# A change to a kernel

A Trainium2 kernel in raw Bass. Each change is traced through the code before it is run; then its result is given, and at the end why.

## The inputs

From the reference program:

~~~python
kernel_name = 'mk_seq_postln_d2_jaxref_r8_927d2f'
~~~

The reference program's inputs, by name, type and shape:

~~~text
L0_attn_x: float32 [4, 512, 256]
L0_attn_wq: float32 [256, 2048]
L0_attn_w_down: float32 [256, 128]
L0_attn_w_up: float32 [128, 4096]
L0_attn_wo: float32 [2048, 256]
L0_ffn_W_router: float32 [256, 8]
L0_ffn_W_gate: float32 [256, 688]
L0_ffn_W_up: float32 [256, 688]
L0_ffn_W_down: float32 [688, 256]
L0_ffn_sA_gate: float32 [256, 8]
L0_ffn_sB_gate: float32 [8, 688]
L0_ffn_sA_up: float32 [256, 8]
L0_ffn_sB_up: float32 [8, 688]
L0_ffn_sA_down: float32 [688, 8]
L0_ffn_sB_down: float32 [8, 256]
L0_ffn_A_gate: float32 [8, 256, 8]
L0_ffn_B_gate: float32 [8, 8, 688]
L0_ffn_A_up: float32 [8, 256, 8]
L0_ffn_B_up: float32 [8, 8, 688]
L0_ffn_A_down: float32 [8, 688, 8]
L0_ffn_B_down: float32 [8, 8, 256]
L0_ffn_expert_bias: float32 [8]
L1_attn_Wq: float32 [256, 2048]
L1_attn_Wk: float32 [256, 2048]
L1_attn_Wv: float32 [256, 2048]
L1_attn_Wo: float32 [2048, 256]
L1_attn_bo: float32 [256]
L1_ffn_gate_w: float32 [64, 256]
L1_ffn_w_gate: float32 [64, 256, 176]
L1_ffn_w_up: float32 [64, 256, 176]
L1_ffn_w_down: float32 [64, 176, 256]
L1_ffn_sw_gate: float32 [256, 352]
L1_ffn_sw_up: float32 [256, 352]
L1_ffn_sw_down: float32 [352, 256]
~~~

## The kernel

This version passes the check below. Parts that the changes do not touch are left out, as marked.

~~~python
from contextlib import ExitStack
import numpy as np
import concourse.bass as bass
from concourse import mybir
ALU = mybir.AluOpType
ACT = mybir.ActivationFunctionType
AX_X = mybir.AxisListType.X
F32 = mybir.dt.float32
F32R = mybir.dt.float32r
BF16 = mybir.dt.bfloat16
U32 = mybir.dt.uint32
P = 128
BATCH, T, D = 4, 512, 256
TOK = BATCH * T
TILES = TOK // P
TPB = T // P
KD = D // P
HEADS, DH = 16, 128
PAIRS = HEADS // 2
STEPS = 2 * BATCH
# ... lines 21 to 40 left out
MASKED = -1.0e30
ROPE_BASE = 10000.0
HALVES = ((0, 0), (0, 1), (1, 0))
def program(nc, io, out):
    ctx = ExitStack()
    with ctx:
        def sem(name):
            return ctx.enter_context(nc.semaphore(name))
        def wait_past(engine, signal, count):
            if not (isinstance(count, int) and count <= 0):
                engine.wait_ge(signal, count)
        ps = ctx.enter_context(nc.psum_tensor("ps", [P, 8, 512], F32))
        BS, BA, BW, BO = 0, 2, 4, 7
# ... lines 54 to 67 left out
        causal = place("causal", 74, [P, T], BF16)
# ... lines 69 to 75 left out
        U_low = place("U_low", 89, [P, HEADS, D], F32R)
        U_high = place("U_high", 174, [P, HEADS, D], F32R)
# ... lines 78 to 80 left out
        nm = place("nm", 153.25, [P, 2, TPB])
# ... lines 82 to 93 left out
        oT_high = place("oT_high", 172, [P, T], F32R)
        oT_low = place("oT_low", 197, [P, T], F32R)
# ... lines 96 to 100 left out
        dn_high = [place(f"dn_high{j}", at, [M0, FT0 // 2, D + NL], F32R) for j, at in enumerate((198.6875, 150))]
# ... lines 102 to 105 left out
        x1T = [[place(f"x1T{i}{h}", at + 4 * h, [P, KD, T], F32R) for h in range(2)] for i, at in enumerate((60, 102))]
# ... lines 107 to 110 left out
        hid_high = [place(f"hid_high{j}", at, [M0, 2, T], F32R) for j, at in enumerate((170, 186, 154))]
# ... lines 112 to 141 left out
        wk3_later = [place(f"wk3_later{h}", at, [P, CHUNKS - 1, KD, CH], F32R) for h, at in enumerate((190, 98))]
        x2T = [[place(f"x2T{b}{h}", at + 4 * h, [P, KD, T], F32R) for h in range(2)] for b, at in enumerate((60, 20, 28, 36))]
# ... lines 144 to 158 left out
        x3T = [[place(f"x3T{i}{h}", a, [P, KD, T], F32R) for h, a in enumerate(at)]
               for i, at in enumerate(((100, 117), (109, 113), (32, 36), (48, 52)))]
        rows = [place(f"rows{i}", at, [P, TPB, ROW]) for i, at in enumerate((61, 56, 104, 40))]
# ... lines 162 to 184 left out
        onehot = [place(f"onehot{h}", at, [P, TOK], F32R) for h, at in enumerate((32, 76))]
# ... lines 186 to 206 left out
        eg = [place(f"eg{i}", at, [P, 4, 2, 2, I1]) for i, at in enumerate(EXPERTS_AT)]
        ed = [place(f"ed{i}", at + 11, [IH, 4, 2, D]) for i, at in enumerate(EXPERTS_AT)]
# ... lines 209 to 221 left out
        olo_ready, olo_first = x_turned, KD * BATCH
# ... lines 223 to 227 left out
        scores_ready, negmax_ready, probs_ready = sem("scores_ready"), sem("negmax_ready"), sem("probs_ready")
        scores_seen = sem("scores_seen")
# ... lines 230 to 233 left out
        out_ready, acc_added, rinv_ready = sem("out_ready"), sem("acc_added"), sem("rinv_ready")
# ... lines 235 to 274 left out
        e_loaded_first = (16, 16, 16, 16, 32, 64)
        rows_stored = [sem("rows_stored"), rope_loaded, la_loaded, dn_loaded]
        rows_stored_first = (0, 16, 16 * 8, 16 * 13)
        dchain = sem("dchain")
        var_ready, rstd_ready = sem("var_ready"), sem("rstd_ready")
        x1_ready, x1_turned, x1hi_ready, x1lo_ready = sem("x1_ready"), sem("x1_turned"), sem("x1hi_ready"), sem("x1lo_ready")
        logits_ready, sig_ready, xa_ready, xa_turned = sem("logits_ready"), sem("sig_ready"), sem("xa_ready"), sem("xa_turned")
        xahi_ready, xalo_ready = sem("xahi_ready"), sem("xalo_ready")
        gate_ready, gated_ready, hid_ready = sem("gate_ready"), sem("gated_ready"), sem("hid_ready")
        down_ready, ha_ready, ha_turned, haT_ready, ffn_ready = (
            sem("down_ready"), sem("ha_ready"), sem("ha_turned"), sem("haT_ready"), sem("ffn_ready"))
        ffn_added = sem("ffn_added")
        hidhi_ready, hidhi_first = pt_copied, 4 * STEPS * PAIRS
        hidlo_ready, hidlo_first = ptlo_ready, 3 * STEPS * PAIRS
        x2_ready, x2hi_ready, x2lo_ready = sem("x2_ready"), sem("x2hi_ready"), sem("x2lo_ready")
        LOOK = 4
        PROJECTIONS = STEPS * PAIRS
        x_dram = io["L0_attn_x"].rearrange("b (i p) d -> b p i d", p=P)
        out_dram = out.rearrange("b (i p) d -> b p i d", p=P)
        wq_dram = io["L0_attn_wq"].rearrange("(k p) n -> p k n", p=P)
        wup_dram = io["L0_attn_w_up"].rearrange("p (h w d) -> p h w d", w=2, d=DH)
        wo_dram = io["L0_attn_wo"].rearrange("(h p) n -> p h n", p=DH)
        def gate_banks(b, m):
            return (5, 6) if m != 1 else (4, 7) if b < 2 else (2, 7)
        def x3_bank(b, k):
            return (1, 5)[k] if b < 2 else k
        def gate_buffer(b, m):
            return gated4[1 if b < 2 and m == 1 else 0]
        def shared_bank(b, h):
            return 7 if h else 4 if b < 2 else 2
        SCATTERED = GROUPS - 2
        last_banks = ((5, 6), (0, 1), (3, 4), (2, 7))
        down_dram = io["L1_ffn_w_down"].rearrange("x (p k) n -> p x (k n)", k=2)
        def wait_rows(engine, b):
            engine.wait_ge(rows_stored[b], rows_stored_first[b] + (48 if b == 0 else 32))
        def wait_gathered(engine, quarters):
            for q in quarters:
                engine.wait_ge(gathered[q], 16 * (GROUPS // 4))
        w0_pieces = [([h[:, k, w, :] for h in gu], gu_in[:, k, w, :]) for k in range(KD) for w in range(2)]
        w0_pieces.insert(2, ([h[:] for h in la], la_in[:]))
        w0_pieces.append(([h[:] for h in lb], lb_in[:]))
        w0_hi_at = {4: (0, 1), 5: (2, 3, 4), 6: (5,)}
        w0_lo_at = {5: (0, 1), 6: (2,), 7: (3, 4, 5)}
        def x1_bank(b):
            return 4 if b else BA
        def logits_bank(b):
# ... lines 321 to 326 stand in the diff
            for b in range(BATCH):
                sp.dma_start(acc[:, b * TPB:(b + 1) * TPB, :], x_dram[b]).then_inc(x_in[b], 16)
            def load_pair(g):
                wait_past(sp, wq_lo, g)
                sp.dma_start(wq_in[:], wq_dram[:, :, bass.ds(g * (2 * DH), 2 * DH)]).then_inc(wq_loaded, 16)
                wait_past(sp, wk_lo, g)
                sp.dma_start(wk_in[:].rearrange("p (h d) -> p h d", h=2),
                             wup_dram[:, bass.ds(g * 2, 2), 0, :]).then_inc(wk_loaded, 16)
            load_pair(0)
            sp.dma_start(rope[:], io["rope"].rearrange("w p t -> p w t")).then_inc(rope_loaded, 16)
            sp.dma_start(wv[:], wup_dram[:, :, 1, :]).then_inc(wvo_loaded, 16)
            sp.dma_start(wo[:], wo_dram).then_inc(wvo_loaded, 16)
            with sp.Fori(1, PAIRS) as g:
                load_pair(g)
            sp.wait_ge(out_ready, 2 * STEPS * (PAIRS - 2))
            for w, name in enumerate(("gate", "up")):
                sp.dma_start(gu_in[:, :, w, :], io["L0_ffn_W_" + name].rearrange("(k p) n -> p k n", p=P)).then_inc(gu_loaded, 16)
            def load_small():
                for w, name in enumerate(("gate", "up")):
                    sp.dma_start(lb_in[0:R0, w, :], io["L0_ffn_sB_" + name]).then_inc(lb_loaded, 16)
                    sp.dma_start(lb_in[R0:NL, w, :], io["L0_ffn_B_" + name].rearrange("e r n -> (e r) n")).then_inc(lb_loaded, 16)
                sp.dma_start(la_in[:, :, 0:E0], io["L0_ffn_W_router"].rearrange("(k p) n -> p k n", p=P)).then_inc(la_loaded, 16)
                for w, name in enumerate(("gate", "up")):
                    at = E0 + w * NL
                    sp.dma_start(la_in[:, :, at:at + R0], io["L0_ffn_sA_" + name].rearrange("(k p) n -> p k n", p=P)).then_inc(la_loaded, 16)
                    for k in range(KD):
                        sp.dma_start(la_in[:, k, at + R0:at + NL].rearrange("p (e r) -> p e r", r=R0),
                                     io["L0_ffn_A_" + name].rearrange("e (k p) r -> k p e r", p=P)[k]).then_inc(la_loaded, 16)
            for lo, hi, size in ((0, 4, 115), (4, 6, 114)):
                inner = slice(F0S[lo][0], F0S[hi - 1][0] + size)
                sp.dma_start(dn[0:size, lo:hi, 0:D],
                             io["L0_ffn_W_down"][inner, :].rearrange("(i p) n -> p i n", p=size)).then_inc(dn_loaded, 16)
                sp.dma_start(dn[0:size, lo:hi, D:D + R0],
                             io["L0_ffn_sA_down"][inner, :].rearrange("(i p) n -> p i n", p=size)).then_inc(dn_loaded, 16)
                for i in range(lo, hi):
                    sp.dma_start(dn[0:size, i, D + R0:D + NL].rearrange("p (e r) -> p e r", r=R0),
                                 io["L0_ffn_A_down"][:, F0S[i][0]:F0S[i][0] + size, :].rearrange("e p r -> p e r")).then_inc(dn_loaded, 16)
            sp.dma_start(ebias[:], io["L0_ffn_expert_bias"].rearrange("(a e) -> a e", a=1).broadcast_to([P, E0])).then_inc(la_loaded, 16)
            w3 = {n: io["L1_attn_W" + n].rearrange("(k p) n -> p k n", p=P) for n in "qkv"}
            wo3_dram = io["L1_attn_Wo"].rearrange("(j p) n -> p j n", p=P)
            sp.wait_ge(roped, 4 * STEPS * PAIRS)
            load_small()
            sp.dma_start(bo_sb[:], io["L1_attn_bo"].rearrange("(a e) -> a e", a=1).broadcast_to([P, D])).then_inc(dn_loaded, 16)
            sp.wait_ge(acc_added, 4 * STEPS * PAIRS)
            sp.dma_start(ldn[0:R0, :], io["L0_ffn_sB_down"]).then_inc(dn_loaded, 16)
            sp.dma_start(ldn[R0:NL, :], io["L0_ffn_B_down"].rearrange("e r n -> (e r) n")).then_inc(dn_loaded, 16)
            def load_chunk(c):
                cols = bass.ds(c * CH, CH)
# ... lines 375 to 380 left out
                sp.dma_start(wo3_in[:], wo3_dram[:, bass.ds(c * PPC, PPC), :]).then_inc(wo3_loaded, 16)
                wait_past(sp, wk3_ready, c)
                sp.dma_start(wk3_in[:], w3["k"][:, :, cols]).then_inc(wk3_loaded, 16)
            def load_key_sums(n, half):
                sp.wait_ge(ks_stored, 16 * n + 16)
                if not (isinstance(n, int) and n < 2):
# ... lines 387 to 401 left out
            for w, name in enumerate(("gate", "up")):
# ... lines 403 to 407 left out
            def load_hidden(s):
                i = s % RING
                for w, name in enumerate(("gate", "up")):
# ... lines 411 to 451 left out
        def _(pool):
            nc.gpsimd.memset(ident[:], 0.0).then_inc(zeroed, 1)
            nc.gpsimd.memset(causal[:], 0.0).then_inc(zeroed, 1)
# ... lines 455 to 461 left out
            nc.gpsimd.affine_select(out=causal[:, T - P:T], in_=causal[:, T - P:T], compare_op=ALU.is_ge, fill=MASKED, base=0,
                                    pattern=[[-1, P]], channel_multiplier=1).then_inc(consts_ready, 1)
            def rotate(dst, b, idx, parity, scores_before):
                pool.wait_ge(products_ready, 2 * idx + 2)
                if scores_before is not None:
                    pool.wait_ge(scores_ready, scores_before)
                byc, bys = prod[parity]
                for h in range(2):
# ... lines 470 to 472 left out
                    nc.gpsimd.tensor_tensor(dst[64:128, h, b, :], bys[r, 0, :], byc[r, 1, :],
                                            ALU.add).then_inc(roped, 1)
# ... lines 475 to 477 left out
            def u_rest(j, turned):
                pool.wait_ge(roped, 4 * turned)
                pool.wait_ge(uhi_ready, uhi_first + j + 1)
                nc.gpsimd.tensor_tensor(U_low[:, 2 * j:2 * j + 2, :], U[:, 2 * j:2 * j + 2, :],
                                        U_high[:, 2 * j:2 * j + 2, :].bitcast(F32), ALU.subtract).then_inc(ulo_ready, 1)
# ... lines 483 to 487 left out
            def pair(g, first, last):
                for n in range(STEPS - LOOK if last else STEPS):
                    b = (n + LOOK) // 2 % BATCH
                    if last and n == 2:
                        pool.wait_ge(roped, 4 * (g * STEPS + LOOK + n))
                        root(1)
                        pool.wait_ge(rstd_ready, 1)
                    before = g * (4 * STEPS) + 4 * (2 * (n // 2) - 2)
                    if first and n < STEPS - LOOK:
                        before = None
                    rotate((qT, kT)[n % 2], b, g * STEPS + (LOOK + n), n % 2, before)
# ... lines 499 to 516 left out
            pool.wait_ge(acc_added, 4 * STEPS * PAIRS)
# ... lines 518 to 533 left out
            def halve_wk3(c, between=None):
                pool.wait_ge(wk3_loaded, 16 * c + 16)
                if isinstance(c, int) and c == 0:
                    o = [w[:] for w in wk3_first]
                else:
                    o = [w[:, bass.ds(c - 1, 1), :, :].rearrange("p c k n -> p (c k) n") for w in wk3_later]
# ... lines 540 to 638 left out
            for s in range(GROUPS):
                nc.gpsimd.indirect_dma_start(out=xg[:, s, :], out_offset=None, in_=rows_dram,
                                             in_offset=bass.IndirectOffsetOnAxis(ap=gidx[:, s:s + 1], axis=0)).then_inc(gathered[s // 4], 16)
            pool.wait_ge(sidx_ready, 1)
            for s in range(SCATTERED):
# ... lines 644 to 650 left out
                nc.gpsimd.indirect_dma_start(out=sums_dram, out_offset=bass.IndirectOffsetOnAxis(ap=sidx[:, s:s + 1], axis=0),
                                             in_=xg[:, s, 0:D], in_offset=None, compute_op=ALU.add).then_inc(scattered, 16)
# ... lines 653 to 655 left out
        def _(act):
            def copy(o, i):
                return nc.scalar.activation(o, i, ACT.Copy)
            def split_wq(g):
                act.wait_ge(wq_loaded, 16 * g + 16)
                nc.scalar.activation(wq[0][:], wq_in[:], ACT.Copy, scale=SCALE).then_inc(wq_hi, 1)
# ... lines 662 to 671 left out
            def u_high(j):
                act.wait_ge(u_copied, 8 + j)
                copy(U_high[:, 2 * j:2 * j + 2, :], U[:, 2 * j:2 * j + 2, :]).then_inc(uhi_ready, 1)
# ... lines 675 to 714 left out
            def step(g, n, first, last):
                s = g * STEPS + n
                start = first and n == 0
                hh = n % 2
                def exps(i):
                    act.wait_ge(negmax_ready, 4 * s + i + 1)
# ... lines 721 to 723 left out
                    nc.scalar.activation(probs[hh][:, off:off + (i + 1) * P], ps[:, BS + i % 2, 0:(i + 1) * P], ACT.Exp,
                                         bias=nm[:, hh, i:i + 1], scale=-1.0,
                                         accum_out=rs[:, hh, i:i + 1]).then_inc(probs_ready, 1)
                exps(0)
                exps(1)
                if not start:
                    act.wait_ge(pv_done, s)
                    copy(oT_high[:], ps[:, BO, :]).then_inc(ot_copied, 1)
# ... lines 732 to 742 left out
                copy(pT[:, 0, 0:2 * P], ps[:, BW + 2, 0:2 * P])
                copy(pT[:, 1, P:2 * P], ps[:, BW + 2, 2 * P:3 * P]).then_inc(pt_copied, 1)
                act.wait_ge(transposed, 3 * s + 2)
                copy(pT[:, :, 2 * P:3 * P], ps[:, BW, 0:3 * P].rearrange("p (k q) -> p k q", q=P)).then_inc(pt_copied, 1)
                act.wait_ge(transposed, 3 * s + 3)
                copy(pT[:, :, 3 * P:4 * P], ps[:, BW + 1, 0:3 * P].rearrange("p (k q) -> p k q", q=P)).then_inc(pt_copied, 1)
                copy(pT_end[:], ps[:, BW + 1, 3 * P:4 * P]).then_inc(pt_copied, 1)
# ... lines 750 to 755 left out
            def pair(g, first, last):
                for n in range(STEPS):
# ... lines 758 to 778 left out
            def x2_rows(b):
                act.wait_ge(x2_ready, b * TPB + TPB)
                t = bass.ds(b * TPB, TPB)
                copy(x2[0][:, t, 0:D - 1], acc[:, t, 0:D - 1]).then_inc(x2hi_ready, 1)
            def dn_halves(j):
                act.wait_ge(dn_loaded, 13 * 16)
                if j:
                    act.wait_ge(acc_added, 4 * STEPS * PAIRS)
# ... lines 787 to 791 left out
            def ffn0(b, last):
                for m, (f, size) in enumerate(F0S):
# ... lines 794 to 816 left out
            act.wait_ge(pv_done, STEPS * PAIRS)
            copy(oT_high[:], ps[:, BO, :]).then_inc(ot_copied, 1)
# ... lines 819 to 823 left out
            def keys(n, p, bank=1):
                act.wait_ge(k_ready, 4 * n + (p + 1))
                if p == 0 and not (isinstance(n, int) and n == 0):
                    act.wait_ge(g_ready, 2 * n)
                relu(k3[0][:, p, :], ps[:, bank, :]).then_inc(khi_ready, 1)
            def grams(n, half):
                for k in (1, 0):
                    act.wait_ge(g_ready, 2 * n + (2 - k))
                    if k == 1 and not (isinstance(n, int) and n == 0):
# ... lines 833 to 838 left out
            def turned(u):
                act.wait_ge(qt_ready, u + 1)
                if not (isinstance(u, int) and u == 0):
# ... lines 842 to 900 left out
            def exps4(b):
                act.wait_ge(nmx4_ready, b + 1)
                for i in range(TPB):
                    nc.scalar.activation(e4[:, i, :], ps[:, 2, i * E1:(i + 1) * E1], ACT.Exp, bias=nmx4[:, i:i + 1],
                                         accum_out=sm4[:, i:i + 1]).then_inc(exp4, 1)
# ... lines 906 to 953 left out
            def outputs4(s):
# ... lines 955 to 963 left out
                nc.scalar.activation(y_in[s % 2][:], ps[:, 3, 0:D], ACT.Copy, scale=wslot[:, s:s + 1]).then_inc(y_scaled, 1)
# ... lines 965 to 985 left out
            for b in range(BATCH - 1):
                act.wait_ge(shift_ready, b + 1)
                for t in range(b * TPB, b * TPB + TPB):
                    nc.scalar.activation(fin[:, t, :], fin[:, t, :], ACT.Identity, bias=shift16[:, t:t + 1],
                                         scale=rstd16[:, t:t + 1]).then_inc(out_done, 1)
        @block.vector
        def _(dve):
# ... lines 993 to 1001 left out
            def o_rest(s):
                dve.wait_ge(ot_copied, s + 1)
                rest(oT_low[:], ps[:, BO, :], oT_high[:]).then_inc(olo_ready, 1)
            def products(idx, parity, early, between=None):
# ... lines 1006 to 1008 left out
                for w in range(2):
                    if w and between is not None:
# ... lines 1011 to 1014 left out
                for k in range(KD):
                    dve.wait_ge(xhi_ready, 2 * b + k + 1)
                    rest(xT[1][:, k, b * T:(b + 1) * T], ps[:, 2 * b + k, :],
                         xT[0][:, k, b * T:(b + 1) * T]).then_inc(xlo_ready, 1)
            def c_rests(b):
                dve.wait_ge(chi_ready, b + 1)
                rest(cT[1][:, b * T:(b + 1) * T], ps[:, b, :], cT[0][:, b * T:(b + 1) * T]).then_inc(clo_ready, 1)
            x_rests(0)
            dve.wait_ge(wd_hi, 1)
            rest(wd[1][:], wd_in[:], wd[0][:]).then_inc(wd_lo, 1)
            x_rests(1)
            x_rests(2)
            c_rests(0)
            x_rests(3)
            for b in range(1, BATCH):
                c_rests(b)
            split_wq(0)
            split_wk(0)
            for b in range(BATCH):
                dve.wait_ge(ctok_ready, b + 1)
                rest(c_tok[1][:, b, :, :], ps[:, 4 + b, 0:(TPB - 1) * P].rearrange("p (i l) -> p i l", i=TPB - 1),
                     c_tok[0][:, b, :, :]).then_inc(clo_ready, 1)
            dve.wait_ge(rope_loaded, 16)
            dve.wait_ge(consts_ready, 5)
            for idx in range(LOOK - 1):
                products(idx, idx % 2, idx < 2)
            done = [0, 0]
            def link(ins):
                done[1] += 1
                return ins.then_inc(dchain, 1)
            def settle():
                dve.wait_ge(dchain, done[0] + done[1])
            def settle_by_memset():
                settle()
                nc.vector.memset(scratch[:], 0.0)
            def tiles(b):
                return [acc[:, bass.ds(b * TPB + i, 1), :] for i in range(TPB)]
            def statistics(tiles, n):
                nc.vector.memset(scratch[:], 0.0)
                for i, a in enumerate(tiles):
                    link(nc.vector.bn_stats(stat[:, i, :], a))
                settle_by_memset()
                for i in range(len(tiles)):
                    link(nc.vector.bn_aggr(meanvar[:, i, :], stat[:, i, :]))
                settle()
# ... lines 1060 to 1082 stand in the diff
                nc.vector.reciprocal(rinv[:, hh, :], rs[:, hh, :]).then_inc(rinv_ready, 1)
                dve.wait_ge(pt_copied, 4 * s + 1)
                rest(pT_low[:, 0, 0:2 * P], ps[:, BW + 2, 0:2 * P], pT[:, 0, 0:2 * P])
                rest(pT_low[:, 1, P:2 * P], ps[:, BW + 2, 2 * P:3 * P], pT[:, 1, P:2 * P]).then_inc(ptlo_ready, 1)
                for i in (2, 3):
# ... lines 1088 to 1093 stand in the diff
                    split_wk(g + 1)
                if last:
                    if n == 2:
                        dve.wait_ge(acc_added, 4 * s)
                        statistics(tiles(0), None)
                    if n == 3:
                        dve.wait_ge(rstd_ready, 1)
                        for i, a in enumerate(tiles(0)):
                            nc.vector.tensor_scalar(a, a, meanvar[:, i, 0:1], rstd[:, i:i + 1],
                                                    ALU.subtract, ALU.mult).then_inc(x1_ready, 1)
                    if n == 6:
                        x1_rests(0)
                    if n in w0_lo_at:
                        for m in w0_lo_at[n]:
                            halves, whole = w0_pieces[m]
                            dve.wait_ge(w0_hi, w0_first + m + 1)
                            rest(halves[1], whole, halves[0]).then_inc(w0_lo, 1)
            def x1_rests(b):
                for k in range(KD):
                    dve.wait_ge(x1hi_ready, b * KD + (k + 1))
                    rest(x1T[b % 2][1][:, k, :], ps[:, x1_bank(b) + k, :], x1T[b % 2][0][:, k, :]).then_inc(x1lo_ready, 1)
# ... lines 1115 to 1131 stand in the diff
            pair(PAIRS - 1, False, True)
            def norm1(b):
                statistics(tiles(b), 2 * b)
                dve.wait_ge(x1_turned, 2 * b)
                for i, a in enumerate(tiles(b)):
                    nc.vector.tensor_scalar(x1s[:, i, :], a, meanvar[:, i, 0:1], rstd[:, i:i + 1],
                                            ALU.subtract, ALU.mult).then_inc(x1_ready, 1)
                for i, a in enumerate(tiles(b)):
                    link(nc.vector.tensor_scalar(a, a, meanvar[:, i, 0:1], rstd[:, i:i + 1], ALU.subtract, ALU.mult))
            def route0(b):
                bank = logits_bank(b)
                dve.wait_ge(sig_ready, b + 1)
                link(nc.vector.tensor_tensor(biased[:], sig[:], ebias[:].rearrange("p (a e) -> p a e", a=1).broadcast_to([P, TPB, E0]),
                                             ALU.add))
                settle_by_memset()
                for i in range(TPB):
                    link(nc.vector.max(top8[:, i, :], biased[:, i, :]))
                settle_by_memset()
                for i in range(TPB):
                    link(nc.vector.max_index(topi[:, i, :], top8[:, i, :], biased[:, i, :]))
                settle()
                link(nc.vector.tensor_copy(topf[:], topi[:]))
                settle()
                for n, o in enumerate((one0, one1)):
                    link(nc.vector.tensor_tensor(o[:], iota8[:, 0:E0].rearrange("p (a e) -> p a e", a=1).broadcast_to([P, TPB, E0]),
                                                 topf[:, :, n:n + 1].broadcast_to([P, TPB, E0]), ALU.is_equal))
                settle()
                link(nc.vector.tensor_tensor(one0[:], one0[:], one1[:], ALU.add))
                settle()
                link(nc.vector.tensor_tensor(picked[:], one0[:], sig[:], ALU.mult))
                settle()
                link(nc.vector.tensor_reduce(den[:], picked[:], AX_X, ALU.add))
                settle()
                link(nc.vector.tensor_scalar(den[:], den[:], 1e-8, float(R0), ALU.add, ALU.mult))
                settle()
                link(nc.vector.reciprocal(den[:], den[:]))
                settle()
                link(nc.vector.tensor_tensor(wnext[:, :, 1:1 + E0], picked[:],
                                             den[:].rearrange("p (i a) -> p i a", a=1).broadcast_to([P, TPB, E0]), ALU.mult))
                settle()
                for i in range(TPB):
                    w = wnext[:, i:i + 1, :].rearrange("p a (e r) -> p a e r", r=1).broadcast_to([P, 2, 1 + E0, R0])
                    nc.vector.tensor_tensor(
                        xa[:, i, :].rearrange("p (w e r) -> p w e r", w=2, r=R0),
                        ps[:, bank + i // 2, (i % 2) * NA + E0:(i % 2 + 1) * NA].rearrange("p (w e r) -> p w e r", w=2, r=R0),
# ... lines 1177 to 1187 left out
            def norm2(b):
                for i, a in enumerate(tiles(b)):
                    nc.vector.tensor_scalar(a, a, meanvar[:, i, 0:1], rstd[:, i:i + 1],
                                            ALU.subtract, ALU.mult).then_inc(x2_ready, 1)
            def add_bias(b):
                dve.wait_ge(x2lo_ready, b + 1)
                r = acc[:, b * TPB:(b + 1) * TPB, :]
                return nc.vector.tensor_tensor(r, r, bo_sb[:].rearrange("p (a n) -> p a n", a=1).broadcast_to([P, TPB, D]), ALU.add)
# ... lines 1196 to 1206 left out
            def ffn0(b, last):
                for m, (f, size) in enumerate(F0S):
                    dve.wait_ge(gated_ready, b * FT0 + (m + 1))
                    if m == 0 and not (isinstance(b, int) and b == 0):
# ... lines 1211 to 1245 left out
                for i, a in enumerate(tiles(b)):
                    dve.wait_ge(ffn_ready, b * TPB + (i + 1))
                    nc.vector.tensor_tensor(a, a, ps[:, i:i + 1, 0:D], ALU.add).then_inc(ffn_added, 1)
# ... lines 1249 to 1256 left out
            o_rest(STEPS * PAIRS - 1)
            add(STEPS * PAIRS - 1, STEPS - 1)
            xa_rests(0)
            dve.wait_ge(acc_added, 4 * STEPS * PAIRS)
# ... lines 1261 to 1271 left out
            def add3(u, tile):
                a = acc[:, tile, :]
                dve.wait_ge(out3_ready, u + 1)
                nc.vector.tensor_tensor(a, a, ps[:, 6 + tile % 2, 0:D], ALU.add).then_inc(added3, 1)
            def statistics16(b, source, between=None):
                for t in range(b * TPB, b * TPB + TPB):
                    if between is not None and t == b * TPB + TPB // 2:
# ... lines 1279 to 1285 left out
                nc.vector.tensor_scalar(vareps16[:, at], meanvar16[:, at, 1], EPS, None, ALU.add).then_inc(var_ready, 1)
# ... lines 1287 to 1300 left out
            def chunk3(c, first, last):
                for b in range(BATCH):
                    n = c * BATCH + b
                    for i in range(TPB):
# ... lines 1305 to 1334 left out
                        nc.vector.tensor_reduce(nrm[:], qk[:].rearrange("p (h e) -> p h e", e=64), AX_X, ALU.add).then_inc(norm_ready, 1)
# ... lines 1336 to 1414 left out
            def take_slots():
                dve.wait_ge(slots_turned, 1)
                nc.vector.tensor_scalar(idxf[:], ps[:, 3, 2 * P:2 * P + GROUPS], -1.0, float(TOK), ALU.mult, ALU.add).then_inc(idx_ready, 1)
# ... lines 1418 to 1462 left out
            def scatter_rows():
# ... lines 1464 to 1466 left out
                for o in range(2):
                    link(nc.vector.tensor_scalar(spare[:, o:GROUPS:2], idxf[:, o:GROUPS:2], -1.0, lane[:, o:o + 1], ALU.mult, ALU.add))
# ... lines 1469 to 1471 left out
                nc.vector.tensor_tensor(sidx[:], spare[:], idxf[:], ALU.add).then_inc(sidx_ready, 1)
            def weigh(q):
# ... lines 1474 to 1479 left out
                nc.vector.tensor_reduce(wslot[:, 4 * q:4 * q + 4], wtmp[:, 4 * q:4 * q + 4, :], AX_X, ALU.add).then_inc(wslot_ready, 1)
# ... lines 1481 to 1504 left out
            for s in range(GROUPS):
# ... lines 1506 to 1516 left out
                if s == 12:
                    dve.wait_ge(consts4, 10)
                    dve.wait_ge(down4, 2 * BATCH)
                    link(nc.vector.tensor_scalar(spare[:, 0:2], idxf[:, SCATTERED:GROUPS], float(-(TOK // 2)), None, ALU.add))
                if s in (12, 13):
                    h = s - 12
                    settle()
                    for half, index in enumerate((idxf[:, s + 2:s + 3], spare[:, h:h + 1])):
                        nc.vector.tensor_scalar(onehot[h][:, half * (TOK // 2):(half + 1) * (TOK // 2)], tokens[:], index, None,
                                                ALU.is_equal).then_inc(onehot_ready, 1)
            def add_sums(b):
                dve.wait_ge(sums_loaded[b], sums_loaded_first[b] + 16)
                dve.wait_ge(y_summed, SCATTERED // 2 + b + 1)
                for j, bank in enumerate(last_banks[b]):
                    t = b * TPB + 2 * j
                    link(nc.vector.tensor_tensor(fin[:, t:t + 2, :], fin[:, t:t + 2, :],
                                                 ps[:, bank, :].rearrange("p (i n) -> p i n", i=2), ALU.add))
                settle()
            def first_sums():
                dve.wait_ge(y_summed, SCATTERED // 2 + 1)
                for j, bank in enumerate(last_banks[0]):
                    t = 2 * j
                    link(nc.vector.tensor_tensor(acc[:, t:t + 2, :], acc[:, t:t + 2, :],
                                                 ps[:, bank, :].rearrange("p (i n) -> p i n", i=2), ALU.add))
                settle()
            def add_first_sums():
                dve.wait_ge(sums_loaded[0], sums_loaded_first[0] + 16)
                link(nc.vector.tensor_tensor(fin[:, 0:TPB, :], fin[:, 0:TPB, :], acc[:, 0:TPB, :], ALU.add))
# ... lines 1545 to 1564 left out
        def _(pe):
            def mm3(o, lhs, rhs, start, stop):
                for j, (a, c) in enumerate(HALVES):
# ... lines 1568 to 1598 left out
                    t0 = b * T + i * P
                    for h in range(2):
                        last = pe.matmul(ps[:, 4 + b, i * P:(i + 1) * P], cT[h][:, t0:t0 + P], identr[:],
                                         start=h == 0, stop=h == 1)
                last.then_inc(c_turned, 1)
            def project(which, b, idx, g):
                if not (isinstance(idx, int) and idx == 0):
                    pe.wait_ge(products_ready, 2 * idx)
                pe.wait_ge(wq_lo if which == 0 else wk_lo, g + 1)
                t = slice(b * T, (b + 1) * T)
                for half in range(2):
                    o = ps[:, BA + half, :]
                    if which == 0:
                        for k in range(KD):
                            last = mm3(o, lambda a: wq[a][:, k, half:2 * DH:2], lambda c: xT[c][:, k, t], k == 0, k == KD - 1)
                    else:
                        last = mm3(o, lambda a: wk[a][:, half:2 * DH:2], lambda c: cT[c][:, t], True, True)
                last.then_inc(proj_ready, 1)
            def turn_wv():
                pe.wait_ge(wvo_loaded, 32)
                for j in range(4):
                    if j == 2:
                        pe.wait_ge(ctok_ready, 4)
                        pe.wait_ge(clo_ready, BATCH + 4)
                    for i in range(4):
                        last = pe.transpose(ps[:, (0, 1, 4, 5)[j], i * P:(i + 1) * P], wv[:, 4 * j + i, :], ident[:])
                    last.then_inc(wv_turned, 1)
            def multiply_wv_wo(j):
                pe.wait_ge(wvT_ready, max(j // 2 + 1, (1, 1, 1, 2, 3, 4, 1, 1)[j]))
                if j >= 6:
                    pe.wait_ge(u_copied, j - 5)
                for i in range(2):
                    last = pe.matmul(ps[:, (6, 7, 0, 1, 4, 5, 6, 7)[j], i * D:(i + 1) * D], wvT[:, 2 * j + i, :],
                                     wo[:, 2 * j + i, :], start=True, stop=True)
                last.then_inc(u_ready, 1)
            project(0, 0, 0, 0)
            turn_wv()
            multiply_wv_wo(0)
            for idx in range(1, LOOK):
                project(idx % 2, idx // 2, idx, 0)
                for j in range(3 * idx - 2, min(3 * idx + 1, 8)):
                    multiply_wv_wo(j)
            pe.wait_ge(u_copied, 4)
            def pv_and(s, n):
# ... lines 1643 to 1649 stand in the diff
                                  start=k == 0 and h == 0, stop=False)
                pe.wait_ge(pt_copied, 4 * s + 4)
                pe.matmul(ps[:, BO, 3 * P:T], c_end[:, b, :], pT_end[:], start=False, stop=False)
                pe.wait_ge(ptlo_ready, 3 * s + 3)
                for k in range(TPB - 1):
                    last = pe.matmul(ps[:, BO, k * P:T], c_tok[0][:, b, k, :], pT_low[:, k, k * P:T],
                                     start=False, stop=k == TPB - 2)
# ... lines 1657 to 1674 stand in the diff
                    pe.wait_ge(xalo_ready, b * 2)
                rows_in = x1s if b else acc
                for k in range(KD):
                    for i in range(TPB):
                        last = pe.transpose(ps[:, x1_bank(b) + k, i * P:(i + 1) * P], rows_in[:, i, k * P:(k + 1) * P], ident[:])
                    last.then_inc(x1_turned, 1)
            def step(g, n, first, last_pair):
                s = g * STEPS + n
                b, hh = n // 2, n % 2
                before = (s - 1, g if n else g - 1, (n - 1) % STEPS)
                def scores(i):
                    if not (first and n == 0 and i < 2):
                        pe.wait_ge(probs_ready, 4 * s + i - 1)
                    bank = BS + i % 2
                    pe.matmul(ps[:, bank, 0:(i + 1) * P], qT[:, hh, b, i * P:(i + 1) * P], kT[:, hh, b, 0:(i + 1) * P],
                              start=True, stop=True).then_inc(scores_ready, 1)
                pe.wait_ge(roped, g * (4 * STEPS) + 4 * (2 * b + 2))
                scores(0)
                scores(1)
                if not (first and n == 0):
                    pv_and(before[0], before[2])
                scores(2)
                scores(3)
                if first and n == 1:
                    pe.wait_ge(ulo_ready, ulo_first + 1)
                if not (first and n == 0):
                    project_out(*before)
                if n + LOOK < STEPS or not last_pair:
                    project((n + LOOK) % 2, (n + LOOK) // 2 % BATCH, s + LOOK, g if n + LOOK < STEPS else g + 1)
                if n == 6 and last_pair:
                    pe.wait_ge(products_ready, 2 * PROJECTIONS)
                    turn_x1(0)
                for i in range(TPB):
                    pe.wait_ge(probs_ready, 4 * s + i + 1)
                    if first and n == 0 and i == 0:
                        pe.wait_ge(u_copied, 8)
# ... lines 1711 to 1718 stand in the diff
                        off = P * (i * (i + 1) // 2 + k)
                        last = pe.transpose(ps[:, bank, at * P:(at + 1) * P], probs[hh][:, off:off + P], ident[:])
                    if i:
                        last.then_inc(transposed, 1)
            def pair(g, first, last):
                for n in range(STEPS):
                    step(g, n, first, last)
            pair(0, True, False)
            pe.wait_ge(ulo_ready, ulo_first + HEADS // 2)
            with pe.Fori(1, PAIRS - 1) as g:
                pair(g, False, False)
            pair(PAIRS - 1, False, True)
            def first_products(b):
                pe.wait_ge(x1lo_ready, b * KD + KD)
                if b:
                    pe.wait_ge(xa_ready, b * TPB)
                for i in range(TPB):
                    for k in range(KD):
                        last = mm3(ps[:, logits_bank(b) + i // 2, (i % 2) * NA:(i % 2 + 1) * NA],
                                   lambda a: x1T[b % 2][a][:, k, i * P:(i + 1) * P], lambda c: la[c][:, k, :], k == 0, k == KD - 1)
                last.then_inc(logits_ready, 1)
            def turn_xa(b):
                pe.wait_ge(xa_ready, b * TPB + TPB)
                pe.wait_ge(x1lo_ready, b * KD + KD)
                for w in range(2):
                    for i in range(TPB):
                        last = pe.transpose(ps[0:NL, xa_bank(b) + w, i * P:(i + 1) * P], xa[:, i, w * NL:(w + 1) * NL], ident[:])
                    last.then_inc(xa_turned, 1)
            def turn_x2(b, bank):
                pe.wait_ge(x2_ready, b * TPB + TPB)
                for k in range(KD):
                    for i in range(TPB):
                        last = pe.transpose(ps[:, bank + k, i * P:(i + 1) * P],
                                            acc[:, b * TPB + i, k * P:(k + 1) * P], ident[:])
                    last.then_inc(x2_turned, 1)
            def base_products(b, m, w):
                f, size = F0S[m]
                for k in range(KD):
                    mm3(ps[0:size, 2 * w + m % 2, :], lambda a: gu[a][:, k, w, f:f + size],
                        lambda c: x1T[b % 2][c][:, k, :], k == 0, False)
            def ffn0(b, first, last_one):
                def base(m, w):
                    base_products(b, m, w)
                def lora(m, w):
# ... lines 1763 to 1794 left out
                for i in range(TPB):
# ... lines 1796 to 1799 left out
                    for m, (f, size) in enumerate(F0S):
# ... lines 1801 to 1805 left out
                    for m, (f, size) in enumerate(F0S):
# ... lines 1807 to 1816 left out
                for i in range(TPB):
                    pe.matmul(ps[:, i, 0:D], haT[:, i * P:(i + 1) * P], ldn[:], start=False, stop=True,
                              skip_group_check=True).then_inc(ffn_ready, 1)
            pe.wait_ge(w0_lo, w0_first + 3)
            first_products(0)
            pv_and(STEPS * PAIRS - 1, STEPS - 1)
            pe.wait_ge(w0_lo, w0_first + 5)
            base_products(0, 0, 1)
            project_out(STEPS * PAIRS - 1, PAIRS - 1, STEPS - 1)
# ... lines 1826 to 1830 left out
            def queries(u, b, i):
                if not (isinstance(u, int) and u == 0):
# ... lines 1833 to 1837 left out
            def keys(n, c, b, p, bank=1):
                if not (isinstance(n, int) and n == 0):
                    pe.wait_ge(klo_ready, 4 * n + p)
                t = slice(p * P, p * P + P)
                at_first = isinstance(c, int) and c == 0
                for k in range(KD):
                    last = mm3(ps[:, bank, :], lambda a: x2T[b][a][:, k, t],
                               lambda h: wk3_first[h][:, k, :] if at_first else wk3_later[h][:, bass.ds(c - 1, 1), k, :],
                               k == 0, k == KD - 1)
                last.then_inc(k_ready, 1)
            def grams(n, b):
                pe.wait_ge(klo_ready, 4 * n + 4)
                for k in (1, 0):
                    if not (isinstance(n, int) and n == 0):
# ... lines 1852 to 1859 left out
            def key_values(n):
                pe.wait_ge(g_copied, 2 * n + 2)
                for p in range(PPC):
                    for k in (1, 0):
                        for h in range(2):
                            j = slice(p * P + 64 * h, p * P + 64 * h + 64)
                            last = pe.matmul(ps[64 * h:64 * h + 64, 2, j], wv3[:, k, j], g3[:, k, j],
                                             start=k == 1, stop=k == 0, skip_group_check=True)
                last.then_inc(kv_ready, 1)
            def turn(u):
                pe.wait_ge(qs_ready, u + 1)
                if not (isinstance(u, int) and u == 0):
# ... lines 1872 to 1883 left out
            def outputs(u, n, i):
# ... lines 1885 to 1887 left out
                if not (isinstance(u, int) and u < 2):
# ... lines 1889 to 1991 left out
            def turn_slots():
                pe.wait_ge(kept_ready, 1)
                pe.wait_ge(consts4, 3)
                for x in range(4):
                    last = pe.matmul(ps[32 * x:32 * x + 32, 3, 2 * P:2 * P + GROUPS], kept[:], lanes[:, x, :], start=True, stop=True,
                                     skip_group_check=True)
                last.then_inc(slots_turned, 1)
            def down4_products(b, h):
                if h == 0:
                    pe.wait_ge(hid4_ready, b * FT1 + FT1)
                for j in range(2):
                    i = 2 * h + j
                    for m, (f, size) in enumerate(F1T):
# ... lines 2005 to 2050 left out
            def gate_up(s):
# ... lines 2052 to 2054 left out
                for k in range(KD):
                    for x in range(4):
                        r = slice(32 * x, 32 * x + 32)
                        last = pe.matmul(ps[r, 1, 0:2 * I1], xsT[s % 2][:, k, r], eg[s % RING][:, x, :, k, :],
                                         start=k == 0, stop=k == KD - 1, skip_group_check=True)
# ... lines 2060 to 2066 left out
            def down(s):
# ... lines 2068 to 2070 left out
                for k in range(2):
                    for x in range(4):
                        r = slice(32 * x, 32 * x + 32)
                        last = pe.matmul(ps[r, 3, 0:D], hET[:, k, r], ed[s % RING][:, x, k, :],
                                         start=k == 0, stop=k == 1, skip_group_check=True)
# ... lines 2076 to 2097 left out
            def shared_of_second(j):
# ... lines 2099 to 2102 left out
                pe.matmul(ps[:, last_banks[1][j], :], ident[:], acc[:, t:t + 2, :].rearrange("p i n -> p (i n)"),
                          start=True, stop=True, skip_group_check=True)
# ... lines 2105 to 2124 left out
            def last_rows(b):
# ... lines 2126 to 2132 left out
                for i in range(TPB):
# ... lines 2134 to 2137 left out
                    for h in range(2):
                        for j, part in enumerate((y_in[h], y_rest[h])):
                            last = pe.matmul(o, onehot[h][:, t * P:(t + 1) * P], part[:], start=b == 0 and h == j == 0,
                                             stop=h == j == 1, skip_group_check=b == 1)
# ... lines 2142 to 2173 left out
~~~

## The check

Each version is built for the chip and then run in the instruction-level simulator with its race detector on. The run must end, and the outputs must be finite and agree with the reference within bounds. A version can fail by a data race, a semaphore race, a deadlock, NaN or inf, wrong values, a read of memory that it has not written, or a refusal by the build. The simulator fills memory that was never written with NaN and refuses most reads of bytes that still belong to an earlier tile. The race detector takes semaphore waits and drains, with what follows from them, as order. Queue order serves between TensorE's matmuls and transposes, except in the row-tile case below; on another engine it does not order a compute instruction's write after an earlier compute instruction's read, whatever the distance. It also counts as data races, when nothing orders them, two engines on one PSUM bank and 32-partition quadrant, reads included; two matmuls from different row tiles of one tiling mode into one bank and quadrant; and two Pool instructions in which different Q7 cores both read or both write the same 16 partitions, the cores being counted from each operand's start partition. A wait on an engine's compute instruction covers its earlier compute instructions. Most reads of SBUF or PSUM bytes last written under another tensor's name are refused, padding included.

## Change 1, to the kernel above

~~~diff
--- before.py
+++ after.py
@@ -321,6 +321,9 @@
             return 6 if b else 0
         def xa_bank(b):
             return 4 if b else 6
+        OUT_TILES = (2, 3, 0, 1)
+        def out_bank(i):
+            return BW if i >= 2 else BO
         block = ctx.enter_context(nc.Block())
         @block.sync
         def _(sp):
@@ -1060,23 +1063,22 @@
                 nc.vector.tensor_scalar(vareps[:], meanvar[:, :, 1], EPS, None, ALU.add).then_inc(var_ready, 1)
                 if n is not None:
                     dve.wait_ge(rstd_ready, n)
+            def top(s, hh, i):
+                dve.wait_ge(scores_ready, 4 * s + i + 1)
+                dve.sem_inc(scores_seen, 1)
+                row = ps[:, BS + i % 2, 0:(i + 1) * P]
+                nc.vector.tensor_tensor_reduce(out=row, in0=row, in1=causal[:, T - (i + 1) * P:T], scale=-1.0, scalar=-MASKED,
+                                               op0=ALU.add, op1=ALU.min, accum_out=nm[:, hh, i:i + 1]).then_inc(negmax_ready, 1)
             def step(g, n, first, last):
                 s = g * STEPS + n
                 hh = n % 2
-                def top(i):
-                    dve.wait_ge(scores_ready, 4 * s + i + 1)
-                    dve.sem_inc(scores_seen, 1)
-                    row = ps[:, BS + i % 2, 0:(i + 1) * P]
-                    nc.vector.tensor_tensor_reduce(out=row, in0=row, in1=causal[:, T - (i + 1) * P:T], scale=-1.0, scalar=-MASKED,
-                                                   op0=ALU.add, op1=ALU.min, accum_out=nm[:, hh, i:i + 1]).then_inc(negmax_ready, 1)
-                top(0)
-                top(1)
+                following = not (last and n == STEPS - 1)
                 if n <= STEPS - LOOK or not last:
                     products(s + (LOOK - 1), (n + 1) % 2, False, None if first and n == 0 else s - 1)
                 else:
                     o_rest(s - 1)
-                top(2)
-                top(3)
+                top(s, hh, 2)
+                top(s, hh, 3)
                 if not (first and n == 0):
                     add(s - 1, (n - 1) % STEPS)
                 dve.wait_ge(probs_ready, 4 * s + 4)
@@ -1088,6 +1090,8 @@
                     dve.wait_ge(pt_copied, 4 * s + 2 * i - 2)
                     q = slice(i * P, (i + 1) * P)
                     rest(pT_low[:, :, q], ps[:, BW + i - 2, 0:3 * P].rearrange("p (k q) -> p k q", q=P), pT[:, :, q]).then_inc(ptlo_ready, 1)
+                    if following:
+                        top(s + 1, 1 - hh, i - 2)
                 if n == 3 and not last:
                     split_wq(g + 1)
                 if n == 4 and not last:
@@ -1115,17 +1119,19 @@
             def add(s, n):
                 b, hh = n // 2, n % 2
                 dve.wait_ge(rinv_ready, s + 1)
-                for i in range(TPB):
-                    dve.wait_ge(out_ready, 2 * s + i // 2 + 1)
-                    if i == 0 and (not isinstance(s, int) or s > 0):
+                for j, i in enumerate(OUT_TILES):
+                    dve.wait_ge(out_ready, 2 * s + j // 2 + 1)
+                    if j == 0 and (not isinstance(s, int) or s > 0):
                         dve.wait_ge(acc_added, 4 * s)
                     a = acc[:, b * TPB + i, :]
-                    nc.vector.scalar_tensor_tensor(out=a, in0=ps[:, BW + i // 2, (i % 2) * D:(i % 2 + 1) * D],
+                    nc.vector.scalar_tensor_tensor(out=a, in0=ps[:, out_bank(i), (i % 2) * D:(i % 2 + 1) * D],
                                                    scalar=rinv[:, hh, i:i + 1], in1=a,
                                                    op0=ALU.mult, op1=ALU.add).then_inc(acc_added, 1)
             def pair(g, first, last):
                 for n in range(STEPS):
                     step(g, n, first, last)
+            top(0, 0, 0)
+            top(0, 0, 1)
             pair(0, True, False)
             with dve.Fori(1, PAIRS - 1) as g:
                 pair(g, False, False)
@@ -1643,7 +1649,7 @@
                 b = n // 2
                 pe.wait_ge(pt_copied, 4 * s + 3)
                 if not isinstance(s, int) or s > 0:
-                    pe.wait_ge(olo_ready, olo_first + s)
+                    pe.wait_ge(acc_added, 4 * s)
                 for k in range(TPB - 1):
                     for h in range(2):
                         pe.matmul(ps[:, BO, k * P:T], c_tok[h][:, b, k, :], pT[:, k, k * P:T],
@@ -1657,18 +1663,17 @@
                 last.then_inc(pv_done, 1)
             def project_out(s, g, n):
                 pe.wait_ge(ot_copied, s + 1)
-                for i in range(TPB):
-                    for part in (U_high, U_low):
-                        pe.matmul(ps[:, BW + i // 2, (i % 2) * D:(i % 2 + 1) * D], oT_high[:, i * P:(i + 1) * P],
-                                  part[:, bass.ds(2 * g + n % 2, 1), :], start=i % 2 == 0 and part is U_high, stop=False,
-                                  skip_group_check=True)
-                pe.wait_ge(olo_ready, olo_first + s + 1)
-                for i in range(TPB):
-                    last = pe.matmul(ps[:, BW + i // 2, (i % 2) * D:(i % 2 + 1) * D], oT_low[:, i * P:(i + 1) * P],
-                                     U_high[:, bass.ds(2 * g + n % 2, 1), :], start=False, stop=True,
-                                     skip_group_check=True)
-                    if i % 2:
-                        last.then_inc(out_ready, 1)
+                head = bass.ds(2 * g + n % 2, 1)
+                for j in range(2):
+                    for i in OUT_TILES[2 * j:2 * j + 2]:
+                        o, t = ps[:, out_bank(i), (i % 2) * D:(i % 2 + 1) * D], oT_high[:, i * P:(i + 1) * P]
+                        pe.matmul(o, t, U_high[:, head, :], start=i % 2 == 0, stop=False, skip_group_check=True)
+                        pe.matmul(o, t, U_low[:, head, :], start=False, stop=False, skip_group_check=True)
+                    pe.wait_ge(olo_ready, olo_first + s + 1)
+                    for i in OUT_TILES[2 * j:2 * j + 2]:
+                        last = pe.matmul(ps[:, out_bank(i), (i % 2) * D:(i % 2 + 1) * D], oT_low[:, i * P:(i + 1) * P],
+                                         U_high[:, head, :], start=False, stop=True, skip_group_check=True)
+                    last.then_inc(out_ready, 1)
             def turn_x1(b):
                 pe.wait_ge(x1_ready, b * TPB + TPB)
                 if b:
@@ -1711,8 +1716,8 @@
                     if not (first and n == 0):
                         if i == 0:
                             pe.wait_ge(ptlo_ready, 3 * s - 2)
-                        if i >= 2:
-                            pe.wait_ge(acc_added, 4 * s - 4 + 2 * (i - 1))
+                        if i == 2:
+                            pe.wait_ge(acc_added, 4 * s - 2)
                     bank = BW + (2, 2, 0, 1)[i]
                     for k in range(i + 1):
                         at = k if i != 1 else k + 1
~~~

### Trace

1. The diff, hunk by hunk.
- `OUT_TILES = (2, 3, 0, 1)` and `out_bank`: tiles 2, 3 go to bank BW = 4, and tiles 0, 1 go to BO = 7.
- DVE `step`: `top` becomes an outer function. `top(s + 1, 1 - hh, 0/1)` moves to the end of step s (banks 0/1, `nm`, `scores_seen`, `negmax_ready`).
- DVE `add`: tile order and banks change (`out_ready`, `acc_added`). `top(0, 0, 0)` and `top(0, 0, 1)` precede the first pair.
- PE `pv_and`: the `olo_ready` wait becomes `acc_added >= 4 * s` (bank 7).
- PE `project_out`: two halves, bank 4 then bank 7 (formerly banks 4 and 5).
- PE transposes: only i = 2 waits on `acc_added`, at 4s-2.

2. Moved tops: do any score counts or parities disagree? Before pair 0, tops 0 and 1 of step 0 wait for `scores_ready` 1 and 2. Step 0 then does tops 2, 3 (3, 4), followed by tops of step 1 (5, 6) with hh = 1. At n = 7 of a middle pair, s+1 is step 0 of the next pair and 1-hh = 0, as that step expects. At s = 63 `following` is false. There are 64·4 tops, each once, so `scores_seen` and `negmax_ready` keep their totals. The parity is right.

3. `nm[:, 1 - hh, 0]` was read by the ACT exps of step s-1. Could the early top overwrite it? DVE has already passed `dve.wait_ge(probs_ready, 4 * s + 4)`, which covers those reads. Bank 0 for step s+1 is written by PE after `probs_ready` 4s+3, and bank 1 after 4s+4. The top then waits on `scores_ready`. PE, DVE and ACT take turns on each bank.

4. Can the early top deadlock? DVE at the end of step s waits for PE scores 0/1 of step s+1. PE reaches them after its transposes of step s, which need `acc_added` 4s-2, given by DVE's `add(s-1)` earlier in step s. It also needs `project(s+4)`, which waits `products_ready` 2(s+4), met by `products(s+3)` at the start of DVE step s. At n = 3, `split_wq(g + 1)` now follows the tops of step 4. PE issues those scores before the project of step 4 that needs `wq_lo`. The same holds at n = 4 with `split_wk`. In the last pair at n = 2, `statistics` follows tops of step 3. Their scores need `roped` only through the fourth unit of the pair, and Pool stops at `root(1)` after six. At n = 6, `x1_rests(0)` follows tops of step 7, and nothing printed in PE step 7's scores needs `x1lo_ready`. No cycle appears.

5. `project_out(s)`, bank 4 half. Its earlier contents are the i = 2 transposes of step s. `pv_and(s)` waited `pt_copied` 4s+4 and `ptlo_ready` 3s+3, so both readers are done. Tile 2 has `start=True`, which clears the bank's bits. Tile 3 has no start and overwrites, and then U_low and oT_low accumulate, as the Trainium skill's PSUM page describes for groups with disjoint columns in one bank. The result is right.

6. Bank 7 half. Does tile 0 overwrite the P·V result before it is read? PE passed `ot_copied` s+1 (the ACT copy) and, in the j = 0 pass, `olo_ready` olo_first+s+1 (the DVE rest). Both readers are finished. Tile 0 clears bank 7 and tile 1 overwrites its half. The j = 1 `olo_ready` wait repeats a met value.

7. The counts in `add`: j = 0, 1 wait `out_ready` 2s+1 for tiles 2, 3, and j = 2, 3 wait 2s+2 for tiles 0, 1. For s = 1 these are 3 and 4, matching the increments. `rinv[:, hh, i]` and the acc tile still go by i.

8. Reuse inside the loop. `pv_and(s)` starts bank 7 after `acc_added` 4s, so all four adds of s-1 have read it. For s = 1 this is 4, and for s = 62 it is 248. Those adds come in DVE step s, and the PE call comes in step s+1. The i = 2 transpose waits 4s-2, meaning tiles 2 and 3 of s-1 were read from bank 4. The i = 3 transpose uses bank 5, which no longer holds outputs. Its previous readers were covered by `pv_and(s-1)`. The loop is ordered.

9. What follows the loop, where bank 7 still holds tiles 0, 1 of s = 63? PE issues `first_products(0)` (banks 0, 1), `pv_and(63)`, `base_products(0, 0, 1)` (bank 2), then `project_out(63)`. The next user of bank 7 is `turn_xa(0)`: `xa_bank` returns `4 if b else 6`, so w = 0 writes bank 6 and w = 1 writes `ps[0:NL, 7, ...]`. The call itself is in lines left out, but the PE code from `first_products(0)` to `project_out(63)` is contiguous, and xa cannot be formed before `first_products(0)`. So the call falls after `project_out(63)`.

10. Does something make that write wait for `add(63)`? `turn_xa` waits `xa_ready` 4 and `x1lo_ready` 2. On DVE the contiguous tail is `o_rest(63)`, `add(63, 7)`, `xa_rests(0)`. `xa_rests(0)` needs the turned xa, so the routing that raises `xa_ready` must come before `o_rest(63)`. Hence `xa_ready` 4 is raised before `add(63)` and cannot cover it, and `x1lo_ready` comes from step 6. Formerly this was safe: bank 7's last reader was `o_rest(63)`, covered by `olo_ready` inside `project_out(63)`, and the adds read banks 4 and 5, which `turn_xa(0)` avoids.

11. Now `add(63)` reads bank 7 for tiles 0 and 1, its last two instructions, while PE may transpose into partitions 0 to NL of the same bank. PE follows `project_out(63)` with no printed wait on `acc_added` 256. A wait could stand in the five unprinted PE lines, though none is printed, and the b = 0 choice of banks 6, 7 is what a turn beside the adds calls for. The PSUM page calls TensorE writing and VectorE reading one bank and quadrant a collision. Even with no overlap in time, nothing would order the transpose after the read, so tiles 0, 1 could also be lost.

12. Weighing. Loop counts, accumulation bits and progress hold. The fault met is at the hand-over to the feed-forward block: the w = 1 transposes of `turn_xa(0)` against the bank-7 reads of `add(63)`. The detector should report it as unordered access on any schedule, before the wrong values it could cause are compared. The remaining doubt is a wait in the unprinted lines. The forecast is a data race.

Verdict before the run: it fails with a data race (chance of passing: 17 in 100).

### Result

The version failed with a data race.

~~~text
PsumBankConflict: PSUM bank conflict (core 0): DVE READ(ps) and the earlier PE WRITE(ps) both use PSUM bank 7, partitions 0-31, and nothing orders them: the earlier instruction is PE instruction #3064 and engine DVE is only synchronized with PE instructions through #3050.
Prior Instruction I-8580 :  PE Matmult out=[dt.float32@ps_set+3968:[[4096, 72], [1, 128]]] in=[dt.float32@ident_set:[[128, 128], [1, 128]], dt.float32@xa_set+504:[[576, 128], [1, 72]]] start_tensor_calc=True stop_tensor_calc=True is_transpose=True tile_size=(128, 128) tile_position=(0, 0)  update:S[xa_turned]++1
Current Instruction I-4407 : DVE TensorScalarPtr wait:S[out_ready]>=128 out=[dt.float32@acc_set+3072:[[4096, 128], [1, 256]]] in=[dt.float32@ps_set+3584:[[4096, 128], [1, 256]], dt.float32@rinv_set+4:[[8, 128], [1, 1]], dt.float32@acc_set+3072:[[4096, 128], [1, 256]]] op0=AluOpType.mult reverse0=False op1=AluOpType.add reverse1=False apply_transpose=False is_tensor_scalar_addr=False is_scalar_tensor_tensor=True is_tensor_tensor_scan=False negate_second_output=False  update:S[acc_added]++1
~~~

## Trying a fix

Step 11 found it: PE #3064 is the w = 1, i = 3 transpose of `turn_xa(0)` at ps+3968; DVE's read at ps+3584 is tile 0 of `add(63)`, with PE known through #3050. `turn_xa(0)` must await `acc_added` 256 before entering bank 7.

~~~diff
--- before.py
+++ after.py
@@ -1747,4 +1747,6 @@
                 pe.wait_ge(x1lo_ready, b * KD + KD)
                 for w in range(2):
+                    if w and not b:
+                        pe.wait_ge(acc_added, 4 * STEPS * PAIRS)
                     for i in range(TPB):
                         last = pe.transpose(ps[0:NL, xa_bank(b) + w, i * P:(i + 1) * P], xa[:, i, w * NL:(w + 1) * NL], ident[:])
~~~

The count 256 is the total of `acc_added`, so every bank-7 read of `add(63)` precedes the w = 1 transposes and what follows them. No cycle should arise: `add(63)` needs `out_ready` 128, raised before #3064, and stands before `xa_rests(0)`. Bank 6 needs no new wait. The remaining risk is a fault in unprinted later lines that the first report hid, which looks small. Chance of passing: 90 in 100.

The patched version passed the check.

The run confirms that the order now given suffices in the simulator; the patched version was not run on a chip. It cures the fault: 256 is reached by the add of tile 1, the last reader of bank 7, so the wait asks for no more than is needed. The w = 1 transposes of `turn_xa(0)` can no longer overlap `add(63)`; those of w = 0 still can. Change 1 stays whole.

## Why change 1 failed

The rule is the checker's: two engines on one PSUM bank and quadrant need an order between them. The PSUM page forbids the same pairing on the chip when the two accesses fall at the same time.

Before the change `add` read banks 4 and 5, and the `olo_ready` wait in `project_out(63)` covered bank 7's last reader, `o_rest(63)`. A chip could be harmed: that page describes `PSUM_COLLISION` with wrong reads, and a transpose landing first would overwrite sums in partitions 0-71 (not run).

The trace in hindsight. Steps 9 to 11 decided it. The recounts agree: `acc_added` 4 and 248 for s = 1 and 62, 256 at the end, 64·4 tops, and `out_ready` 3 and 4 for s = 1.

Steps 9 and 10 rested on left-out lines for the place of the `turn_xa(0)` call and of the routing before `o_rest(63)`, and step 11 left open a wait in five unprinted PE lines. The message settles that last doubt: nothing orders the two accesses. Step 8 is wrong in one phrase: of the four adds of s-1 only those of tiles 0 and 1 read bank 7, while tiles 2 and 3 are read from bank 4; the wait for 4s still covers both bank-7 reads. The patched version, which keeps the moved tops, also supports steps 2 to 4 in the simulator.

To carry over. When a loop's results move to another PSUM bank, follow that bank past the loop's end to its next writer, and check that the writer's waits cover the new last reader and not only the old one.
